# First hand-synchronised version of a pre-norm block: linear attention with split-precision ELU features, then an eight-expert top-2 mixture

A Trainium2 kernel in raw Bass, reviewed for correctness before it was run.

## The reference

~~~python
import numpy as np
import jax
import jax.numpy as jnp
def _softmax(x, axis=-1):
    return jax.nn.softmax(x, axis=axis)
def _gelu(x):
    return jax.nn.gelu(x, approximate=True)
def _silu(x):
    return jax.nn.silu(x)
def _sigmoid(x):
    return jax.nn.sigmoid(x)
def _layernorm(x, axis=-1, eps=1e-05):
    m = jnp.mean(x, axis=axis, keepdims=True)
    v = jnp.var(x, axis=axis, keepdims=True)
    return (x - m) / jnp.sqrt(v + eps)
def _scatter_add(tgt, idx, src, axis=0):
    return tgt.at[idx].add(src)
def _segment_sum(src, seg, n):
    return jax.ops.segment_sum(src, seg, n)
kernel_name = 'mk_seq_preln_d1_jaxref_r8_72a439'
def setup_inputs(seed: int=0):
    np.random.seed(seed)
    _w = jnp.asarray
    def _L0_attn_setup():
        import jax, jax.numpy as jnp
        import numpy as np
        B, N, D = (4, 512, 128)
        H, F = (16, 128)
        HD = D // H
        key = jax.random.key(seed)
        k1, k2, k3, k4, k5 = jax.random.split(key, 5)
        x = jax.random.normal(k1, (B, N, D), dtype=jnp.float32)
        W_qkv = jax.random.normal(k2, (3 * D, D), dtype=jnp.float32) * np.sqrt(2.0 / D)
        proj = jax.random.normal(k3, (H, HD, F), dtype=jnp.float32) / np.sqrt(HD)
        W_out = jax.random.normal(k4, (D, D), dtype=jnp.float32) * np.sqrt(2.0 / D)
        b_out = jnp.zeros((D,), dtype=jnp.float32)
        return {'x': x, 'W_qkv': W_qkv, 'proj': proj, 'W_out': W_out, 'b_out': b_out}
    _L0_attn_in = _L0_attn_setup()
    def _L0_ffn_setup():
        import jax, jax.numpy as jnp
        import numpy as np
        EMBED_DIM = 128
        HIDDEN_DIM = 512
        NUM_EXPERTS = 8
        TOP_K = 2
        key = jax.random.key(seed)
        ks = jax.random.split(key, 4)
        std1 = float(np.sqrt(2.0 / EMBED_DIM))
        std2 = float(np.sqrt(2.0 / HIDDEN_DIM))
        x = jax.random.normal(ks[0], (1, 256, EMBED_DIM), dtype=jnp.float32)
        w_router = jax.random.normal(ks[1], (EMBED_DIM, NUM_EXPERTS), dtype=jnp.float32) * 0.02
        w1 = jax.random.normal(ks[2], (NUM_EXPERTS, EMBED_DIM, HIDDEN_DIM), dtype=jnp.float32) * std1
        b1 = jnp.zeros((NUM_EXPERTS, HIDDEN_DIM), dtype=jnp.float32)
        w2 = jax.random.normal(ks[3], (NUM_EXPERTS, HIDDEN_DIM, EMBED_DIM), dtype=jnp.float32) * std2
        b2 = jnp.zeros((NUM_EXPERTS, EMBED_DIM), dtype=jnp.float32)
        return {'x': x, 'w_router': w_router, 'w1': w1, 'b1': b1, 'w2': w2, 'b2': b2}
    _L0_ffn_in = _L0_ffn_setup()
    _d = {'L0_attn_x': _L0_attn_in['x'], 'L0_attn_W_qkv': _L0_attn_in['W_qkv'], 'L0_attn_proj': _L0_attn_in['proj'], 'L0_attn_W_out': _L0_attn_in['W_out'], 'L0_attn_b_out': _L0_attn_in['b_out'], 'L0_ffn_w_router': _L0_ffn_in['w_router'], 'L0_ffn_w1': _L0_ffn_in['w1'], 'L0_ffn_b1': _L0_ffn_in['b1'], 'L0_ffn_w2': _L0_ffn_in['w2'], 'L0_ffn_b2': _L0_ffn_in['b2']}
    _x0 = _d['L0_attn_x']
    _d['L0_attn_x'] = jax.random.normal(jax.random.fold_in(jax.random.key(seed), 1), (8, 256, 128), dtype=_x0.dtype)
    del _x0
    return _d
def reference(L0_attn_x, L0_attn_W_qkv, L0_attn_proj, L0_attn_W_out, L0_attn_b_out, L0_ffn_w_router, L0_ffn_w1, L0_ffn_b1, L0_ffn_w2, L0_ffn_b2):
    def _L0_attn_ref(x, W_qkv, proj, W_out, b_out):
        import jax, jax.numpy as jnp
        import numpy as np
        B, N, D = (4, 512, 128)
        H, F = (16, 128)
        HD = D // H
        b, n, d = x.shape
        qkv = x @ W_qkv.T
        q, k, v = jnp.split(qkv, 3, axis=-1)
        reshp = lambda t: t.reshape(b, n, H, HD).transpose(0, 2, 1, 3)
        q, k, v = (reshp(q), reshp(k), reshp(v))
        q_p = jax.nn.elu(jnp.einsum('bhnd,hdf->bhnf', q, proj)) + 1.0
        k_p = jax.nn.elu(jnp.einsum('bhnd,hdf->bhnf', k, proj)) + 1.0
        kv = jnp.einsum('bhnf,bhnd->bhfd', k_p, v)
        attn = jnp.einsum('bhnf,bhfd->bhnd', q_p, kv)
        k_sum = k_p.sum(axis=2)
        z = 1.0 / (jnp.einsum('bhnf,bhf->bhn', q_p, k_sum) + 1e-08)
        attn = attn * z[..., None]
        attn = attn.transpose(0, 2, 1, 3).reshape(b, n, d)
        return attn @ W_out.T + b_out
    def _L0_ffn_ref(x, w_router, w1, b1, w2, b2):
        import jax, jax.numpy as jnp
        import numpy as np
        EMBED_DIM = 128
        HIDDEN_DIM = 512
        NUM_EXPERTS = 8
        TOP_K = 2
        orig_shape = x.shape
        xf = x.reshape(-1, EMBED_DIM)
        logits = xf @ w_router
        probs = jax.nn.softmax(logits, axis=-1)
        topk_w, topk_idx = jax.lax.top_k(probs, TOP_K)
        mask = jax.nn.one_hot(topk_idx, NUM_EXPERTS, dtype=xf.dtype)
        weights = jnp.sum(topk_w[..., None] * mask, axis=1)
        h = jnp.einsum('te,ieh->tih', xf, w1) + b1
        h = jax.nn.gelu(h)
        out = jnp.einsum('tih,ihe->tie', h, w2) + b2
        out = jnp.sum(out * weights[..., None], axis=1)
        return out.reshape(orig_shape)
    x = L0_attn_x
    x = x + _L0_attn_ref(_layernorm(x, axis=-1), L0_attn_W_qkv, L0_attn_proj, L0_attn_W_out, L0_attn_b_out)
    x = x + _L0_ffn_ref(_layernorm(x, axis=-1), L0_ffn_w_router, L0_ffn_w1, L0_ffn_b1, L0_ffn_w2, L0_ffn_b2)
    return x
_drawn_inputs = setup_inputs
def setup_inputs(seed=0):
    import zlib
    import numpy as np
    out = dict(_drawn_inputs(seed))
    spreads = {'L0_attn_b_out': (0.0, 0.1), 'L0_ffn_b1': (0.0, 0.377), 'L0_ffn_b2': (0.0, 0.378)}
    factors = {}
    for name, (base, spread) in spreads.items():
        noise = np.random.default_rng([zlib.crc32(name.encode()), seed]).standard_normal(out[name].shape)
        drawn = base * np.exp(spread * noise) if base else spread * noise
        out[name] = jnp.asarray(drawn.astype(out[name].dtype))
    for name, factor in factors.items():
        out[name] = (out[name] * factor).astype(out[name].dtype)
    return out
~~~

## The kernel

A first version; none has passed the check yet.

The kernel runs the whole block on one core with explicit semaphores. Layer norm and QKV run per batch. The ELU features come from one K=97 float32r matmul over stacked high and low parts plus a ones row, passing through a four-bank PSUM ring and an eight-slot SBUF ring. Attention's second half, the output projection and the second layer norm of one batch are interleaved with the next batch's features. The FFN routes all tokens once, then accumulates gated experts in PSUM over groups of 512 tokens.

~~~python
from contextlib import ExitStack
import concourse.bass as bass
from concourse import mybir
F32 = mybir.dt.float32
F32R = mybir.dt.float32r
U32 = mybir.dt.uint32
ALU = mybir.AluOpType
ACT = mybir.ActivationFunctionType
AX = mybir.AxisListType
P = 128
D = 128
B, N = 8, 256
T = B * N // P
TPB = N // P
H, HD, F = 16, 8, 128
G = 4
HG = H // G
KS = 97
U = 16
RING = 4
FR = 8
VW = HD + 1
E, HID = 8, 512
C = HID // P
GT = 512
NG = T * P // GT
EPS = 1e-5
def build(nc, x, wqkvT, proj3, woT, bout, wr, w1, b1, w2, b2, ident, expert_no, pick, out):
    with ExitStack() as ctx:
        def sb(name, shape, dt=F32):
            return ctx.enter_context(nc.sbuf_tensor(name, shape, dt))
        def ps(name, shape):
            return ctx.enter_context(nc.psum_tensor(name, shape, F32))
        def sem(name):
            return ctx.enter_context(nc.semaphore(name))
        ident_s = sb("ident_s", [P, P])
        wqkvT_s = sb("wqkvT_s", [D, 3 * D])
        woT_s = sb("woT_s", [D, D])
        bout_s = sb("bout_s", [1, D])
        ones_row = sb("ones_row", [1, P])
        proj_raw = sb("proj_raw", [96, H * F])
        proj_st = sb("proj_st", [KS, H * F], F32R)
        wr_s = sb("wr_s", [D, E])
        w1_s = sb("w1_s", [D, E, HID])
        w2_s = sb("w2_s", [P, E, C, D])
        b1_s = sb("b1_s", [P, E, C])
        b2_s = sb("b2_s", [E, D])
        expert_no_s = sb("expert_no_s", [P, E])
        pick_s = sb("pick_s", [E, E, P])
        half_neg = sb("half_neg", [P, 2])
        x_all = sb("x_all", [P, T, D])
        xn = sb("xn", [P, 2, TPB, D])
        stats = sb("stats", [P, 2, TPB, 6])
        mv = sb("mv", [P, 2, TPB, 2])
        rstd = sb("rstd", [P, 2, TPB])
        xnT = sb("xnT", [D, 2, N])
        qk_hi = sb("qk_hi", [D, 2, T * P], F32R)
        qk_lo = sb("qk_lo", [D, 2, T * P], F32R)
        v_ext = sb("v_ext", [P, T, H, VW])
        stack = sb("stack", [KS, 2, G, 2, N], F32R)
        exps = sb("exps", [P, RING, 512])
        feats = sb("feats", [P, FR, 512])
        kv = sb("kv", [F, 2, H * VW])
        rden = sb("rden", [P, TPB * H])
        attn = sb("attn", [P, TPB, D])
        attnT = sb("attnT", [D, N])
        x1 = sb("x1", [P, T, D])
        xn2 = sb("xn2", [P, TPB, D])
        xn2T = sb("xn2T", [D, T * P])
        lmax = sb("lmax", [P, T])
        lexp = sb("lexp", [P, T, E])
        lsum = sb("lsum", [P, T])
        probs = sb("probs", [P, T, E])
        top8 = sb("top8", [P, T, 8])
        topi = sb("topi", [P, T, 8], U32)
        topf = sb("topf", [P, T, 2])
        chosen = sb("chosen", [P, 2, T, E])
        gate = sb("gate", [P, T, E])
        gateT = sb("gateT", [E, T * P])
        gel = sb("gel", [P, 4, GT])
        gs = sb("gs", [P, 4, GT])
        yT = sb("yT", [D, GT])
        res = sb("res", [P, GT // P, D])
        feat_ps = ps("feat_ps", [P, RING, 512])
        ta_ps = ps("ta_ps", [P, 2, 256])
        qk_ps = ps("qk_ps", [P, 512])
        kv_ps = ps("kv_ps", [P, 512])
        at_ps = ps("at_ps", [P, 512])
        kv_p = kv_ps[:, 0:H * VW]
        y_p = qk_ps[:, 0:TPB * D]
        consts_in = sem("consts_in")
        projw_in = sem("projw_in")
        ffw_in = sem("ffw_in")
        x_in = sem("x_in")
        set_up = sem("set_up")
        proj_split = sem("proj_split")
        ln_stats = sem("ln_stats")
        ln_mv = sem("ln_mv")
        ln_veps = sem("ln_veps")
        ln_rstd = sem("ln_rstd")
        ln_xn = sem("ln_xn")
        xnT_ps = sem("xnT_ps")
        xnT_sb = sem("xnT_sb")
        qk_mm = sem("qk_mm")
        v_mm = sem("v_mm")
        hi_done = sem("hi_done")
        lo_done = sem("lo_done")
        v_done = sem("v_done")
        stack_in = [sem("stack_in_even"), sem("stack_in_odd")]
        feat_mm = sem("feat_mm")
        exp_done = sem("exp_done")
        feat_done = sem("feat_done")
        feat_used = sem("feat_used")
        kv_sb = sem("kv_sb")
        den_done = sem("den_done")
        rden_done = sem("rden_done")
        attn_done = sem("attn_done")
        attnT_ps = sem("attnT_ps")
        attnT_sb = sem("attnT_sb")
        y_mm = sem("y_mm")
        x1_done = sem("x1_done")
        l2_stats = sem("l2_stats")
        l2_mv = sem("l2_mv")
        l2_veps = sem("l2_veps")
        l2_rstd = sem("l2_rstd")
        l2_xn = sem("l2_xn")
        xn2T_ps = sem("xn2T_ps")
        xn2T_sb = sem("xn2T_sb")
        logit_mm = sem("logit_mm")
        route = sem("route")
        lexp_done = sem("lexp_done")
        gateT_ps = sem("gateT_ps")
        gateT_sb = sem("gateT_sb")
        hid_mm = sem("hid_mm")
        gelu_done = sem("gelu_done")
        wb_mm = sem("wb_mm")
        gs_done = sem("gs_done")
        ex_mm = sem("ex_mm")
        yT_sb = sem("yT_sb")
        back_ps = sem("back_ps")
        res_done = sem("res_done")
        stored = sem("stored")
        dve_met, pool_met, sp_met = sem("dve_met"), sem("pool_met"), sem("sp_met")
        lg_all = qk_ps[:, 0:T * E].rearrange("p (t e) -> p t e", e=E)
        block = ctx.enter_context(nc.Block())
        @block.sync
        def _(sp):
            xt = x.rearrange("(t p) d -> p t d", p=P)
            sp.dma_start(x_all[:, 0:4, :], xt[:, 0:4, :]).then_inc(x_in, 16)
            sp.dma_start(ident_s[:], ident).then_inc(consts_in, 16)
            sp.dma_start(wqkvT_s[:], wqkvT).then_inc(consts_in, 16)
            sp.dma_start(woT_s[:], woT).then_inc(consts_in, 16)
            sp.dma_start(bout_s[:], bout).then_inc(consts_in, 16)
            sp.dma_start(proj_raw[:], proj3).then_inc(projw_in, 16)
            sp.dma_start(x_all[:, 4:T, :], xt[:, 4:T, :]).then_inc(x_in, 16)
            sp.dma_start(wr_s[:], wr).then_inc(consts_in, 16)
            sp.dma_start(expert_no_s[:], expert_no).then_inc(consts_in, 16)
            sp.dma_start(pick_s[:], pick).then_inc(consts_in, 16)
            sp.dma_start(w1_s[:], w1.rearrange("e d h -> d e h")).then_inc(ffw_in, 16)
            sp.dma_start(w2_s[:], w2.rearrange("e (c p) d -> p e c d", p=P)).then_inc(ffw_in, 16)
            sp.dma_start(b1_s[:], b1).then_inc(ffw_in, 16)
            sp.dma_start(b2_s[:], b2).then_inc(ffw_in, 16)
            hi_v = qk_hi[:].bitcast(F32).rearrange("p s (b n) -> p s b n", n=N)
            lo_v = qk_lo[:].bitcast(F32).rearrange("p s (b n) -> p s b n", n=N)
            st = stack[:].bitcast(F32)
            def stack_batch(b, k):
                for g in range(G):
                    rows = slice(32 * g, 32 * g + 32)
                    for at, src in ((0, hi_v), (32, lo_v), (64, hi_v)):
                        sp.dma_start(st[at:at + 32, k, g, :, :], src[rows, :, b, :]).then_inc(stack_in[k], 16)
            for b in range(2):
                sp.wait_ge(hi_done, b + 1)
                sp.wait_ge(lo_done, b + 1)
                stack_batch(b, b)
            with sp.Fori(1, B // 2) as i:
                for k in range(2):
                    sp.wait_ge(feat_mm, i * (2 * U) + (k - 1) * U)
                    sp.sem_inc(sp_met)
                    sp.wait_ge(hi_done, i * 2 + (k + 1))
                    sp.sem_inc(sp_met)
                    sp.wait_ge(lo_done, i * 2 + (k + 1))
                    sp.sem_inc(sp_met)
                    hv = qk_hi[:].bitcast(F32).rearrange("p s (i k n) -> p s i k n", n=N, k=2)
                    lv = qk_lo[:].bitcast(F32).rearrange("p s (i k n) -> p s i k n", n=N, k=2)
                    for g in range(G):
                        rows = slice(32 * g, 32 * g + 32)
                        for at, src in ((0, hv), (32, lv), (64, hv)):
                            sp.dma_start(st[at:at + 32, k, g, :, :], src[rows, :, i, k, :]).then_inc(stack_in[k], 16)
            ot = out.rearrange("(g t p) d -> g p t d", p=P, t=GT // P)
            for g in range(NG):
                sp.wait_ge(res_done, g + 1)
                sp.dma_start(ot[g], res[:]).then_inc(stored, 16)
                sp.wait_ge(stored, 16 * (g + 1))
        @block.gpsimd
        def _(pool):
            pool.memset(ones_row[:], 1.0).then_inc(set_up, 1)
            pool.memset(half_neg[:], -0.5).then_inc(set_up, 1)
            pool.memset(v_ext[:, :, :, HD:VW], 1.0).then_inc(set_up, 1)
            pool.wait_ge(set_up, 5)
            def rstd_of(b, k, m_sem, v_sem, r_sem):
                pool.wait_ge(m_sem, b * 2 + 2)
                pool.sem_inc(pool_met)
                pool.tensor_scalar(rstd[:, k, :], mv[:, k, :, 1], EPS, None, ALU.add).then_inc(v_sem, 1)
                pool.wait_ge(v_sem, b + 1)
                pool.tensor_tensor(rstd[:, k, :], rstd[:, k, :], half_neg[:], ALU.pow).then_inc(r_sem, 1)
            with pool.Fori(0, B // 2) as i:
                for k in range(2):
                    rstd_of(i * 2 + k, k, ln_mv, ln_veps, ln_rstd)
            with pool.Fori(0, B // 2) as i:
                for k in range(2):
                    rstd_of(i * 2 + k, k, l2_mv, l2_veps, l2_rstd)
        def batches(eng, body):
            body(0, 0, 0, True, False)
            with eng.Fori(0, B // 2 - 1) as i:
                body(i * 2 + 1, 1, i, True, True)
                body(i * 2 + 2, 0, i + 1, True, True)
            body(B - 1, 1, B // 2 - 1, True, True)
            body(B, 0, B // 2, False, True)
        x_v = x_all[:].rearrange("p (i k) d -> p i (k d)", k=2)
        x1_v = x1[:].rearrange("p (i k) d -> p i (k d)", k=2)
        xn2T_v = xn2T[:].rearrange("p (b n) -> p b n", n=N)
        def at(view, b):
            return view[:, b, :]
        @block.vector
        def _(dve):
            dve.memset(stack[96:97, :, :, :, :].bitcast(F32), 1.0).then_inc(set_up, 1)
            dve.memset(proj_st[96:97, :].bitcast(F32), 1.0).then_inc(set_up, 1)
            dve.wait_ge(projw_in, 16)
            dve.tensor_copy(proj_st[0:96, :], proj_raw[:]).then_inc(proj_split, 1)
            dve.wait_ge(proj_split, 1)
            dve.tensor_tensor(proj_st[64:96, :], proj_raw[64:96, :], proj_st[64:96, :].bitcast(F32),
                              ALU.subtract).then_inc(proj_split, 1)
            xs = x_all[:].rearrange("p (i k j) d -> p i k j d", k=2, j=TPB)
            hi_s = qk_hi[:].rearrange("p s (i k n) -> p s i k n", k=2, n=N)
            lo_s = qk_lo[:].rearrange("p s (i k n) -> p s i k n", k=2, n=N)
            def lo_part(b, i, k):
                dve.wait_ge(hi_done, b + 1)
                dve.tensor_tensor(lo_s[:, :, i, k, :], qk_ps[:].rearrange("p (s n) -> p s n", s=2),
                                  hi_s[:, :, i, k, :].bitcast(F32), ALU.subtract).then_inc(lo_done, 1)
            dve.wait_ge(x_in, 32)
            with dve.Fori(0, B // 2) as i:
                for k in range(2):
                    b = i * 2 + k
                    for j in range(TPB):
                        dve.bn_stats(stats[:, k, j, :], xs[:, i, k, j, :]).then_inc(ln_stats, 1)
                    for j in range(TPB):
                        dve.wait_ge(ln_stats, b * 2 + (j + 1))
                        dve.sem_inc(dve_met)
                        dve.bn_aggr(mv[:, k, j, :], stats[:, k, j, :]).then_inc(ln_mv, 1)
                    dve.wait_ge(ln_rstd, b + 1)
                    dve.wait_ge(xnT_ps, b)
                    for j in range(TPB):
                        dve.tensor_scalar(xn[:, k, j, :], xs[:, i, k, j, :], mv[:, k, j, 0:1], rstd[:, k, j:j + 1],
                                          ALU.subtract, ALU.mult).then_inc(ln_xn, 1)
                    lo_part(b, i, k)
            def body(b, k, r, units, tail):
                for u in range(U if units else 0):
                    dve.wait_ge(exp_done, b * U + (u + 1))
                    if not (isinstance(b, int) and b * U + u < FR):
                        dve.wait_ge(feat_used, b * U + (u + 1 - FR))
                    dve.scalar_tensor_tensor(out=feats[:, u % FR, :], in0=exps[:, u % RING, :], scalar=1.0,
                                             in1=feat_ps[:, u % RING, :], op0=ALU.min, op1=ALU.max
                                             ).then_inc(feat_done, 1)
                    if tail:
                        piece(b, k, u)
                if not units:
                    for u in range(U):
                        piece(b, k, u)
            def piece(b, k, u):
                kp = 1 - k
                ap = at_ps[:, 0:TPB * H * VW].rearrange("p (t v) -> p t v", v=VW)
                if u == 5:
                    dve.wait_ge(feat_used, b * U)
                    dve.tensor_scalar(rden[:], ap[:, :, HD], 1e-8, None, ALU.add).then_inc(den_done, 1)
                    dve.wait_ge(den_done, b)
                    dve.reciprocal(rden[:], rden[:]).then_inc(rden_done, 1)
                    dve.wait_ge(rden_done, b)
                    dve.tensor_tensor(attn[:].rearrange("p j (h d) -> p (j h) d", d=HD), ap[:, :, 0:HD],
                                      rden[:].rearrange("p (t o) -> p t o", o=1).to_broadcast((P, TPB * H, HD)),
                                      ALU.mult).then_inc(attn_done, 1)
                if u == 9:
                    dve.wait_ge(y_mm, b)
                    dve.tensor_tensor(at(x1_v, b - 1), y_p, at(x_v, b - 1), ALU.add).then_inc(x1_done, 1)
                    dve.wait_ge(x1_done, b)
                    dve.sem_inc(dve_met)
                    xv = at(x1_v, b - 1).rearrange("p (j d) -> p j d", j=TPB)
                    for j in range(TPB):
                        dve.bn_stats(stats[:, k, j, :], xv[:, j, :]).then_inc(l2_stats, 1)
                if u == 10:
                    for j in range(TPB):
                        dve.wait_ge(l2_stats, b * 2 + (j - 1))
                        dve.sem_inc(dve_met)
                        dve.bn_aggr(mv[:, kp, j, :], stats[:, k, j, :]).then_inc(l2_mv, 1)
                if u == 12:
                    dve.wait_ge(l2_rstd, b)
                    xv = at(x1_v, b - 1).rearrange("p (j d) -> p j d", j=TPB)
                    for j in range(TPB):
                        dve.tensor_scalar(xn2[:, j, :], xv[:, j, :], mv[:, kp, j, 0:1], rstd[:, kp, j:j + 1],
                                          ALU.subtract, ALU.mult).then_inc(l2_xn, 1)
            batches(dve, body)
            dve.wait_ge(logit_mm, T)
            step = 0
            def link(ins):
                nonlocal step
                step += 1
                ins.then_inc(route, 1)
                dve.wait_ge(route, step)
            link(dve.tensor_reduce(lmax[:], lg_all, AX.X, ALU.max))
            bc = lambda t: t.rearrange("p (t o) -> p t o", o=1).to_broadcast((P, T, E))
            link(dve.tensor_tensor(lexp[:], lg_all, bc(lmax[:]), ALU.subtract))
            dve.wait_ge(lexp_done, 1)
            link(dve.tensor_reduce(lsum[:], lexp[:], AX.X, ALU.add))
            link(dve.reciprocal(lsum[:], lsum[:]))
            link(dve.tensor_tensor(probs[:], lexp[:], bc(lsum[:]), ALU.mult))
            for t in range(T):
                ins = dve.max(top8[:, t, :], probs[:, t, :])
            link(ins)
            for t in range(T):
                ins = dve.max_index(topi[:, t, :], top8[:, t, :], probs[:, t, :])
            link(ins)
            link(dve.tensor_copy(topf[:], topi[:, :, 0:2]))
            en = expert_no_s[:].rearrange("p (o e) -> p o e", o=1).to_broadcast((P, T, E))
            for r in range(2):
                link(dve.tensor_tensor(chosen[:, r, :, :], en,
                                       topf[:, :, r:r + 1].to_broadcast((P, T, E)), ALU.is_equal))
            link(dve.tensor_tensor(chosen[:, 0, :, :], chosen[:, 0, :, :], chosen[:, 1, :, :], ALU.add))
            link(dve.tensor_tensor(gate[:], probs[:], chosen[:, 0, :, :], ALU.mult))
            dve.wait_ge(ffw_in, 64)
            for g in range(NG):
                n = g * E
                for e in range(E):
                    for c in range(C):
                        m = (n + e) * C + c
                        dve.wait_ge(gelu_done, m + 1)
                        dve.wait_ge(wb_mm, n + e + 1)
                        if m >= 4:
                            dve.wait_ge(ex_mm, m - 3)
                        dve.tensor_tensor(gs[:, c, :], gel[:, c, :], at_ps[:], ALU.mult).then_inc(gs_done, 1)
                dve.wait_ge(back_ps, g + 1)
                if g:
                    dve.wait_ge(stored, 16 * g)
                dve.tensor_tensor(res[:].rearrange("p t d -> p (t d)"), kv_ps[:],
                                  x1[:, 4 * g:4 * g + 4, :].rearrange("p t d -> p (t d)"),
                                  ALU.add).then_inc(res_done, 1)
        @block.scalar
        def _(act):
            hi_s = qk_hi[:].rearrange("p s (i k n) -> p s i k n", k=2, n=N)
            v_s = v_ext[:].rearrange("p (i k j) h v -> p i k (j h) v", k=2, j=TPB)
            with act.Fori(0, B // 2) as i:
                for k in range(2):
                    b = i * 2 + k
                    act.wait_ge(xnT_ps, b + 1)
                    act.copy(xnT[:, k, :], ta_ps[:, 0, :]).then_inc(xnT_sb, 1)
                    act.wait_ge(qk_mm, b + 1)
                    act.copy(hi_s[:, :, i, k, :], qk_ps[:].rearrange("p (s n) -> p s n", s=2)).then_inc(hi_done, 1)
                    act.wait_ge(v_mm, b + 1)
                    act.copy(v_s[:, i, k, :, 0:HD],
                             ta_ps[:, 0, :].rearrange("p (t d) -> p t d", d=HD)).then_inc(v_done, 1)
            def body(b, k, r, units, tail):
                for u in range(U if units else 0):
                    if u == 12:
                        act.wait_ge(feat_used, b * U + 8)
                        act.copy(kv[:, k, :], kv_p).then_inc(kv_sb, 1)
                    act.wait_ge(feat_mm, b * U + (u + 1))
                    act.activation(exps[:, u % RING, :], feat_ps[:, u % RING, :], ACT.Exp,
                                   bias=-1.0).then_inc(exp_done, 1)
                    if tail:
                        piece(b, k, u)
                if not units:
                    for u in range(U):
                        piece(b, k, u)
            def piece(b, k, u):
                if u == 9:
                    act.wait_ge(attnT_ps, b)
                    act.copy(attnT[:], ta_ps[:, 1, :]).then_inc(attnT_sb, 1)
                if u == 15:
                    act.wait_ge(xn2T_ps, b)
                    act.copy(at(xn2T_v, b - 1), ta_ps[:, 1, :]).then_inc(xn2T_sb, 1)
            batches(act, body)
            act.wait_ge(route, 2)
            act.activation(lexp[:], lexp[:], ACT.Exp).then_inc(lexp_done, 1)
            act.wait_ge(ffw_in, 64)
            for g in range(NG):
                act.wait_ge(gateT_ps, g + 1)
                act.copy(gateT[:, g * GT:(g + 1) * GT], ta_ps[0:E, :, :].rearrange("p a n -> p (a n)")
                         ).then_inc(gateT_sb, 1)
            for g in range(NG):
                for e in range(E):
                    for c in range(C):
                        m = (g * E + e) * C + c
                        act.wait_ge(hid_mm, m + 1)
                        if m >= 4:
                            act.wait_ge(gs_done, m - 3)
                        act.activation(gel[:, c, :], feat_ps[:, c, :], ACT.Gelu_apprx_tanh,
                                       bias=b1_s[:, e, c:c + 1]).then_inc(gelu_done, 1)
                act.wait_ge(ex_mm, (g + 1) * E * C)
                act.copy(yT[:], qk_ps[:]).then_inc(yT_sb, 1)
        @block.tensor
        def _(pe):
            pe.wait_ge(consts_in, 16 * 7)
            pe.wait_ge(set_up, 5)
            with pe.Fori(0, B // 2) as i:
                for k in range(2):
                    b = i * 2 + k
                    pe.wait_ge(ln_xn, b * 2 + 2)
                    pe.wait_ge(v_done, b)
                    for j in range(TPB):
                        mm = pe.transpose(ta_ps[:, 0, j * P:(j + 1) * P], xn[:, k, j, :], ident_s[:])
                    mm.then_inc(xnT_ps, 1)
                    pe.wait_ge(xnT_sb, b + 1)
                    pe.wait_ge(lo_done, b)
                    for s in range(2):
                        mm = pe.matmul(qk_ps[:, s * N:(s + 1) * N], wqkvT_s[:, s * D:(s + 1) * D], xnT[:, k, :],
                                       start=True, stop=True)
                    mm.then_inc(qk_mm, 1)
                    for j in range(TPB):
                        mm = pe.matmul(ta_ps[:, 0, j * P:(j + 1) * P], xnT[:, k, j * P:(j + 1) * P],
                                       wqkvT_s[:, 2 * D:3 * D], start=True, stop=True)
                    mm.then_inc(v_mm, 1)
            pe.wait_ge(proj_split, 2)
            v_t = v_ext[:].rearrange("p (b j) h v -> p b (j h v)", j=TPB)
            def feature(b, k, u):
                slot = u % RING
                if u < 8:
                    g, j = u // 2, u % 2
                    mm = pe.matmul(feat_ps[:, slot, :], stack[:, k, g, 1, j * P:(j + 1) * P],
                                   proj_st[:, g * 512:(g + 1) * 512], start=True, stop=True)
                else:
                    for h in (2 * (u - 8), 2 * (u - 8) + 1):
                        mm = pe.matmul(feat_ps[:, slot, (h % 2) * N:(h % 2 + 1) * N],
                                       proj_st[:, h * F:(h + 1) * F], stack[:, k, h // HG, 0, :],
                                       start=True, stop=True)
                mm.then_inc(feat_mm, 1)
            def kv_group(b, k, g):
                for h in range(HG * g, HG * g + HG):
                    for j in range(TPB):
                        f = feats[:, (2 * g + j) % FR, (h % HG) * F:(h % HG + 1) * F]
                        v0 = (j * H + h) * VW
                        mm = pe.matmul(kv_ps[:, h * VW:(h + 1) * VW], f, v_t[:, b, v0:v0 + VW],
                                       start=(j == 0), stop=(j == TPB - 1))
                mm.then_inc(feat_used, 2)
            def attn_unit(k, m):
                for h in (2 * m, 2 * m + 1):
                    for j in range(TPB):
                        f = feats[:, (8 + m) % FR, (h % 2) * N + j * P:(h % 2) * N + (j + 1) * P]
                        o = (j * H + h) * VW
                        mm = pe.matmul(at_ps[:, o:o + VW], f, kv[:, k, h * VW:(h + 1) * VW], start=True, stop=True)
                mm.then_inc(feat_used, 1)
            def body(b, k, r, units, tail):
                if units:
                    pe.wait_ge(stack_in[k], r * (12 * 16) + 12 * 16)
                for u in range(U):
                    if units:
                        if not (isinstance(b, int) and b * U + u < RING):
                            pe.wait_ge(feat_done, b * U + (u + 1 - RING))
                        feature(b, k, u)
                        if u in (5, 7, 9, 11):
                            g = (u - 5) // 2
                            pe.wait_ge(feat_done, b * U + (2 * g + 2))
                            kv_group(b, k, g)
                        if u >= 12:
                            if u == 12:
                                pe.wait_ge(kv_sb, b + 1)
                                if not (isinstance(b, int) and b == 0):
                                    pe.wait_ge(attn_done, b)
                            pe.wait_ge(feat_done, b * U + (u - 3))
                            attn_unit(k, u - 12)
                    if tail and u < 4:
                        pe.wait_ge(feat_done, b * U + (u - 3))
                        attn_unit(1 - k, u + 4)
                    if tail and u == 8:
                        pe.wait_ge(attn_done, b)
                        if not (isinstance(b, int) and b == 1):
                            pe.wait_ge(xn2T_sb, b - 1)
                        for j in range(TPB):
                            mm = pe.transpose(ta_ps[:, 1, j * P:(j + 1) * P], attn[:, j, :], ident_s[:])
                        mm.then_inc(attnT_ps, 1)
                    if tail and u == 11:
                        pe.wait_ge(attnT_sb, b)
                        for j in range(TPB):
                            yo = qk_ps[:, j * D:(j + 1) * D]
                            pe.matmul(yo, attnT[:, j * P:(j + 1) * P], woT_s[:], start=True, stop=False)
                            mm = pe.matmul(yo, ones_row[:], bout_s[:], start=False, stop=True)
                        mm.then_inc(y_mm, 1)
                    if tail and u == 15:
                        pe.wait_ge(l2_xn, b * 2)
                        for j in range(TPB):
                            mm = pe.transpose(ta_ps[:, 1, j * P:(j + 1) * P], xn2[:, j, :], ident_s[:])
                        mm.then_inc(xn2T_ps, 1)
            batches(pe, body)
            pe.wait_ge(xn2T_sb, B)
            for t in range(T):
                mm = pe.matmul(qk_ps[:, t * E:(t + 1) * E], xn2T[:, t * P:(t + 1) * P], wr_s[:], start=True, stop=True)
                mm.then_inc(logit_mm, 1)
            pe.wait_ge(route, 12)
            for g in range(NG):
                if g:
                    pe.wait_ge(gateT_sb, g)
                for t in range(4):
                    mm = pe.transpose(ta_ps[0:E, t // 2, (t % 2) * P:(t % 2 + 1) * P], gate[:, 4 * g + t, :], ident_s[:])
                mm.then_inc(gateT_ps, 1)
            pe.wait_ge(gateT_sb, NG)
            pe.wait_ge(ffw_in, 64)
            def up(m):
                g, e, c = m // (E * C), m // C % E, m % C
                if m >= 4:
                    pe.wait_ge(gelu_done, m - 3)
                pe.matmul(feat_ps[:, c, :], w1_s[:, e, c * P:(c + 1) * P], xn2T[:, g * GT:(g + 1) * GT],
                          start=True, stop=True).then_inc(hid_mm, 1)
            def down(m):
                g, e, c = m // (E * C), m // C % E, m % C
                if m % (E * C) == 0:
                    if g:
                        pe.wait_ge(yT_sb, g)
                    pe.matmul(qk_ps[:], b2_s[:], gateT[:, g * GT:(g + 1) * GT], start=True, stop=False)
                if c == 0:
                    if m:
                        pe.wait_ge(gs_done, m)
                    pe.matmul(at_ps[:], pick_s[:, e, :], gateT[:, g * GT:(g + 1) * GT], start=True,
                              stop=True).then_inc(wb_mm, 1)
                pe.wait_ge(gs_done, m + 1)
                pe.matmul(qk_ps[:], w2_s[:, e, c, :], gs[:, c, :], start=False,
                          stop=(m % (E * C) == E * C - 1)).then_inc(ex_mm, 1)
            M = NG * E * C
            for m in range(M + 4):
                if m < M:
                    up(m)
                if m >= 4:
                    down(m - 4)
                    if (m - 3) % (E * C) == 0:
                        g = (m - 3) // (E * C) - 1
                        pe.wait_ge(yT_sb, g + 1)
                        if g:
                            pe.wait_ge(res_done, g)
                        for t in range(4):
                            mm = pe.transpose(kv_ps[:, t * P:(t + 1) * P], yT[:, t * P:(t + 1) * P], ident_s[:])
                        mm.then_inc(back_ps, 1)
_OUT = (B, N, D)
def kernel(L0_attn_x, L0_attn_W_qkv, L0_attn_proj, L0_attn_W_out, L0_attn_b_out, L0_ffn_w_router,
           L0_ffn_w1, L0_ffn_b1, L0_ffn_w2, L0_ffn_b2):
    import numpy as np
    import concourse.bacc as bacc
    from concourse.bass_utils import run_bass_kernel_spmd
    proj = np.asarray(L0_attn_proj)
    proj3 = np.zeros((3, HG, HD, G, HG, F), proj.dtype)
    for j in range(HG):
        proj3[:, j, :, :, j, :] = proj.reshape(G, HG, HD, F)[:, j].transpose(1, 0, 2)
    pick = np.zeros((E, E, P), np.float32)
    for e in range(E):
        pick[e, e, :] = 1.0
    arrays = {
        "x": np.asarray(L0_attn_x).reshape(T * P, D),
        "wqkvT": np.asarray(L0_attn_W_qkv).T,
        "proj3": proj3.reshape(96, H * F),
        "woT": np.asarray(L0_attn_W_out).T,
        "bout": np.asarray(L0_attn_b_out).reshape(1, D),
        "wr": np.asarray(L0_ffn_w_router),
        "w1": np.asarray(L0_ffn_w1),
        "b1": np.asarray(L0_ffn_b1).reshape(E, C, P).transpose(2, 0, 1),
        "w2": np.asarray(L0_ffn_w2),
        "b2": np.asarray(L0_ffn_b2),
        "ident": np.eye(P, dtype=np.float32),
        "expert_no": np.tile(np.arange(E, dtype=np.float32), (P, 1)),
        "pick": pick,
    }
    arrays = {k: np.ascontiguousarray(v) for k, v in arrays.items()}
    nc = bacc.Bacc("TRN2", target_bir_lowering=False, num_devices=1)
    args = [nc.dram_tensor(k, v.shape, mybir.dt.from_np(v.dtype), kind="ExternalInput").ap() for k, v in arrays.items()]
    out = nc.dram_tensor("out", (T * P, D), F32, kind="ExternalOutput").ap()
    build(nc, *args, out)
    r = run_bass_kernel_spmd(nc, [arrays], core_ids=[0])
    return r.results[0]["out"].reshape(B, N, D)
~~~

## The check

The check is the build for the chip, then a run in the instruction-level simulator with its race detector on. The run must end, and the outputs must be finite and agree with the reference within bounds. The ways it can end:

A. it passes
B. a data race: two accesses to the same memory (SBUF, PSUM or DRAM) that nothing orders, a PSUM bank conflict among them
C. a semaphore race: a wait that different increments can meet, or an increment or clear that is not ordered with a wait and can change what the wait sees
D. deadlock or hang: instructions wait on each other for ever, whether the build finds the cycle, the simulator stops, or the run times out
E. NaN or inf turns up in an output or on the way
F. wrong values: finite, but they differ from the reference by more than the check allows
G. a read of memory that was never written or still holds another tile's data, or an access out of bounds
H. the build refuses the kernel: no space, an operand or instruction that the hardware rules do not allow, or a check of the builder such as low-precision accumulation
I. the chip stops the program with an error

## The review, before the run

**Space.** The SBUF tensors sum to about 206,170 bytes per partition, against roughly 212,990 usable. PSUM is exactly eight banks: four for `feat_ps`, one each for `ta_ps`, `qk_ps`, `kv_ps`, `at_ps`.

**Feature rings.**
- For unit n = 16b+u, PE waits `feat_done` >= n-3 before rewriting the `feat_ps` slot, so DVE has read unit n-4. ACT reuses `exps` only after `feat_mm` n+1, so it inherits that order.
- DVE reuses a `feats` slot after `feat_used` >= n-7. The four `kv_group` calls add 2 each, giving 16b+2..8. `attn_unit` adds 9..12 at u=12..15 and 13..16 in the next body. Consumption follows unit order, and the total is 128, which DVE awaits at b=8.

**Stack loads.** Each batch issues 12 DMAs, and PE waits `r * (12 * 16) + 12 * 16`. SP refills slot k after `feat_mm` >= 32i+16(k-1), the last unit of batch b-2. No later DMA can therefore fill an earlier wait.

**PSUM banks.**
- `qk_ps`: ACT reads, then DVE after `hi_done`, then PE after `lo_done`. The y result is read before the next `attn_done`, which PE awaits.
- `ta_ps`: each rewrite follows `xnT_sb`, `v_done`, `attnT_sb`, `xn2T_sb` or `gateT_sb`.
- `kv_ps`: ACT copies after `feat_used` 16b+8, and PE stops at `kv_sb`. In the FFN it is guarded by `res_done`.
- `at_ps`: DVE reads between `feat_used` 16b and `attn_done` b, and PE next writes after `attn_done`. In the FFN, `pick_s` rewrites it after `gs_done` >= m.
- Accumulation groups sharing a bank run one after another. The open expert sum in `qk_ps` has that bank to itself until ACT copies `yT`.

**Same-engine dependences.** `bn_stats` to `bn_aggr`, den to reciprocal to multiply, x1 to `bn_stats`, and every `link` step have a wait. `mv` reaches DVE's normalise through the Pool's `ln_rstd` or `l2_rstd`. Several places signal only on the last instruction of a run, relying on in-order completion.

**Deadlock.**
- DVE stops at u=9 for `y_mm`, which PE gives at u=11. PE needs only `feat_done` 16b+8 and ACT's u=9 copy, both available.
- PE at u=15 waits `l2_xn` 2b, from DVE's u=12 piece through the Pool, which needs no later PE work.
- In the FFN at m=35, PE waits `yT_sb`. ACT copies after `ex_mm` 32, already issued as `down(31)`.
- The last body, b=8, closes all counts.

**Second norm.** `l2_stats` waits of 2b-1 and 2b fit two increments per body from b=1. Pool iteration b-1 uses slot kp, the slot DVE writes and reads.

**Routing.** There are 12 `link` steps, and PE waits `route` 12. ACT takes `lexp` at 2 and DVE waits `lexp_done`. `expert_no_s` reaches DVE through PE's `consts_in` 112 wait (seven DMAs).

**Layout and uninitialised reads.** `proj3` is block diagonal per head group and matches the stack rows. Row 96 of `stack` and `proj_st` is set to one before `set_up` 5. The ones column of `v_ext` gives the denominator. All read PSUM columns are written.

**Numerics.** max(min(exp(z),1), z+1) is ELU+1. hi·hi + lo·hi + hi·lo drops only a lo·lo term. Gelu is the tanh form, as in the reference. A near-tie in top-2 could flip a token, but everything feeding it is close to fp32.

**Least trust.** The doubt lies in forms the builder must accept. `mm.then_inc(feat_used, 2)` increments a compute semaphore by two, where the Trainium skill's overview page speaks of steps of one. `stack` is a float32r operand filled by DMA through F32 views. `bias=-1.0` is an immediate; the skill's ScalarE page says bias may be one. `ALU.pow` runs on the Pool. The values put in `stack` were already rounded by ACT and DVE, and both DMA sides are F32, so no cast is asked of SP.

Chances: A 0.56, B 0.09, C 0.05, D 0.05, E 0.02, F 0.06, G 0.02, H 0.14, I 0.01.

Forecast: A

## The result

The version passed the check.

## Why

The run shows that the version builds, ends, draws no race report and agrees with the reference. No earlier try and no run with a part left out is shown, so each slip below is reasoned and not run.

**Feature rings.** For unit n = 16b+u, PE waits `pe.wait_ge(feat_done, b * U + (u + 1 - RING))`, which is n-3. DVE has then finished reading unit n-4, the last user of that `feat_ps` bank. ACT reuses the `exps` slot after `feat_mm` n+1, which PE signals only after that wait. Loosening the wait by one would let PE rewrite a bank DVE may still be reading.

**`feat_used`.** Four `mm.then_inc(feat_used, 2)` give 8 per batch, and eight `attn_unit` calls give 8 more. `attn_unit` 4 to 7 come at u=0 to 3 of the next body, before its first `kv_group`. The count therefore follows unit order, and DVE's n-7 wait frees exactly the slot of unit n-8.

A step of 1 in `kv_group` would leave the count at 4 after PE's u=11 of batch 0. In code order ACT waits `b * U + 8` before it signals `kv_sb`, and PE waits `kv_sb` at u=12 before any `attn_unit` can add more. ACT would wait for PE and PE for ACT.

**Stack refill.** SP waits `i * (2 * U) + (k - 1) * U`. That is 16 for i=1, k=0 and 32 for i=1, k=1: the last unit of the batch that used the slot. PE emits that unit after its own `stack_in[k]` wait, so a later DMA cannot fill an earlier wait. Without the `feat_mm` wait, both the data and the count would be exposed.

**Shared banks.** `qk_ps` carries Q/K, then y, then logits, then the expert sum. The y made in body b is read before `x1_done` b, which DVE awaits, and the next y follows `attn_done` b+1 from the same engine. `ta_ps` needs one extra link. PE's last value in `pe.wait_ge(v_done, b)` is 7, so nothing awaits the eighth `v_done`. ACT makes that copy before its first `exp_done`, and `attn_done` 1, which PE awaits before the next write to that bank, depends on `exp_done`. The same chain covers `v_ext` of batch 7.

**Crossed waits.** In bodies 1 to 7 DVE stops at u=9 for `y_mm`, having already given `feat_done` 16b+10. PE needs 16b+8 to get through u=11 and ACT's u=9 copy of `attnT`, and neither depends on DVE's wait. At m=35 PE issues `down(31)` before `pe.wait_ge(yT_sb, g + 1)`, so ACT's `ex_mm` wait of 32 can be met. Placing the `yT_sb` wait before `down` would lock the two.

**Expert sum.** The `b2_s` matmul opens each group with `start=True`, the 32 expert matmuls add with `start=False`, and no other group touches `qk_ps` until ACT copies `yT`. A `start=True` on any expert would discard the earlier sum.

**Values.** The ones row makes `feat_ps` equal z+1, and `bias=-1.0` recovers exp(z). The max/min form then equals ELU plus one. Without the bias, every negative z would be wrong.

**Not settled.** The pass does not show how close the output came to the bounds, or how much the high/low split contributed. Nothing waits on `dve_met`, `pool_met` or `sp_met`; whether the kernel needs those increments is not shown.

## On a chip

The agreement rests on the simulator's `Exp` and `Gelu_apprx_tanh`. The Trainium skill's page on ScalarE activation LUTs reports measured `exp` errors of up to 165 units in the last place on trn2; how wide the margin on a chip is, is not shown. Nothing shown runs the float32r path, the `ALU.pow` on the Pool or these semaphore steps on hardware.

## The review in hindsight

The forecast was right. One step it rested on was counting `feat_used` as 2+2+2+2 and then eight ones, in unit order across the body boundary, which closes both the ring reuse and the final 128. The check of the u=9, u=11 and u=15 waits found no cycle there.

One statement is incomplete. The review says of `ta_ps` that "each rewrite follows" one of a list including `v_done`. PE's largest `v_done` wait is 7, so batch 7's V copy is covered not by a `v_done` wait but through ACT's program order and its later signals, such as `exp_done`, which PE's `feat_done` and `attn_done` waits depend on. The conclusion holds, but that chain was not written out.

The SBUF buffers `kv`, `attn`, `attnT` and `xn2` were also not worked through. They are safe by similar chains; for example, DVE rewrites `xn2` only after the next `y_mm`, which PE signals after its transpose. The largest doubt, 0.14 on a build refusal, went to forms the build accepted.

## What to carry to other kernels

When one semaphore counts consumption from two kinds of work, write out its value in program order through a whole period and across the boundary to the next, then compare every wait with that list. For each semaphore that a compute engine increments to guard memory, check that its last increment is either awaited or covered by a chain through the same engine's later signals. To show a DMA's completion, wait on its own semaphore: later compute or `sem_inc` signals of the engine that issued it do not by themselves show that the data has landed. When three engines wait on each other inside one software pipeline, list at each wait what every engine has already signalled, and confirm that no wait the holder must still pass before giving the needed signal depends, directly or through another engine, on a later signal of the engine that is waiting.
